# A change to a kernel

A Trainium2 kernel in raw Bass. Each change is traced through the code before it is run; then its result is given, and at the end why.

## The inputs

From the reference program:

~~~python
kernel_name = 'mk_gnn_ffn_d1_gnn_r32_29fac0'
~~~

The reference program's inputs, by name, type and shape:

~~~text
x: float32 [3125, 256]
src: int32 [50000]
dst: int32 [50000]
edge_weight: float32 [50000]
L0_gnn_W: float32 [256, 256]
L0_gnn_b: float32 [256]
L0_ffn_sW1: float32 [256, 256]
L0_ffn_sb1: float32 [256]
L0_ffn_sW2: float32 [256, 128]
L0_ffn_sb2: float32 [128]
L0_ffn_sW3: float32 [128, 256]
L0_ffn_sb3: float32 [256]
L0_ffn_eW1: float32 [4, 256, 128]
L0_ffn_eb1: float32 [4, 128]
L0_ffn_eW2: float32 [4, 128, 64]
L0_ffn_eb2: float32 [4, 64]
L0_ffn_eW3: float32 [4, 64, 256]
L0_ffn_eb3: float32 [4, 256]
L0_ffn_gW: float32 [256, 4]
L0_ffn_gb: float32 [4]
~~~

## The kernel

This version passes the check below. Parts that the changes do not touch are left out, as marked.

~~~python
from collections import namedtuple
from contextlib import ExitStack
import concourse.bass as bass
from concourse import mybir
P = 128
F32 = mybir.dt.float32
BF16 = mybir.dt.bfloat16
I32 = mybir.dt.int32
ALU = mybir.AluOpType
ACT = mybir.ActivationFunctionType
AX_X = mybir.AxisListType.X
LN_EPS = 1e-5
N_NODES, N_EDGES, D = 3125, 50000, 256
KD = D // P
N_TILES = -(-N_NODES // P)
TAIL = N_NODES - (N_TILES - 1) * P
PAIR = 2 * P
N_CHUNKS = -(-N_EDGES // P)
WHOLE = TAIL // 16 * 16
TAIL_EDGES = N_EDGES - (N_CHUNKS - 1) * P
STEP = 8
COLS = 392
E = 4
H1 = 6
PARTS = 3
BIAS_AT = 32
SPLIT = 2 + PARTS
MIXED = BIAS_AT * (PARTS - 1) + PARTS * (E + 1)
GEN = 4
MARGIN = 28
HALF = P // 2
G_TILES = 18
G_NODES = G_TILES * P + HALF
G_CHUNKS = -(-(G_NODES + MARGIN) // STEP)
SLOT = 32
TRIPLE = 3
BATCH = 12
QUADS = 3
LAST = TRIPLE * 2
N_BATCHES = G_CHUNKS // BATCH + 1
assert G_CHUNKS % BATCH == 0
BASES = G_CHUNKS // TRIPLE
BELOW = MARGIN
RAW_BATCHES = 3
RING = 3
KEEP = 6
ROW_SLOTS = RING * BATCH
WIN = 5
HI = N_TILES
GROUP = 4
BLOCK = 16
STEPS_A, STEPS_B, LOOK = 7, 8, 12
THRESH = STEPS_A * STEPS_B
PADDED = 408
FAR = 1.0e6
Unit = namedtuple("Unit", "kind i tile T tok at")
GATHERED = [Unit("G", 0, 0, 1, P, 0)]
GATHERED += [Unit("G", i, 2 * i - 1, 2, PAIR, (2 * i - 1) * P) for i in range(1, 9)]
GATHERED += [Unit("G", 9, 17, 1, P, 17 * P), Unit("G", 10, G_TILES, 1, HALF, G_TILES * P)]
DENSE = [Unit("D", v, G_TILES + 1 + 2 * v, 2, min(PAIR, N_NODES - G_NODES - v * PAIR), G_NODES + v * PAIR)
         for v in range(3)]
WINDOWS = [-(-u.tok // WIN) for u in DENSE]
LOADED = [-(-n // GROUP) * GROUP for n in WINDOWS]
REC0 = [sum(LOADED[:v]) for v in range(len(DENSE))]
N_WINDOWS = sum(LOADED)
LAST_PAD = N_NODES - 1 + WIN
CHECK0 = G_NODES // STEP - 5
N_CHECK = N_CHUNKS - CHECK0
assert N_EDGES == N_NODES * P // STEP and max(WINDOWS) < THRESH
def first_chunk(b):
    return b * BATCH if b < N_BATCHES - 1 else G_CHUNKS - LAST
def chunk_at(b, pos):
    order = [TRIPLE * g + i for i in range(TRIPLE) for g in range(4)]
    order = [j for j in order if j < batch_size(b)]
    return order[pos]
def batch_size(b):
    return LAST if b == N_BATCHES - 1 else min(BATCH, first_chunk(b + 1) - first_chunk(b))
def quad(b, i):
    return [(pos, chunk_at(b, pos)) for pos in range(batch_size(b)) if chunk_at(b, pos) % TRIPLE == i]
def reach(b):
    return STEP * (batch_size(b) - 1) + 2 * MARGIN + STEP
def batches_of(u):
    lo, hi = u.at, u.at + u.tok
    return [b for b in range(N_BATCHES)
            if STEP * first_chunk(b) - BELOW < hi and STEP * first_chunk(b) - BELOW + reach(b) > lo]
def first_tile(b):
    return (STEP * first_chunk(b) - BELOW) // P
def merges_of(u):
    return [(t, [b for b in batches_of(u) if 0 <= u.tile + t - first_tile(b) < 2]) for t in range(u.T)]
assert all((STEP * first_chunk(b) - BELOW) % P + reach(b) <= 2 * P for b in range(N_BATCHES))
assert all(first_tile(b) == b - 1 - b // 4 for b in range(N_BATCHES))
def users_of(b):
    return [u for u in GATHERED if b in batches_of(u)]
GROUPS = [(v, g) for v in range(len(DENSE)) for g in range(-(-WINDOWS[v] // GROUP))]
BLOCKS = [(v, t0, min(BLOCK, LOADED[v] - t0)) for v in range(len(DENSE))
          for t0 in range(0, LOADED[v], BLOCK)]
def block_of(v, g):
    return [(w, t0 // BLOCK) for w, t0, _ in BLOCKS].index((v, g * GROUP // BLOCK))
BANKS = 2
EARLY, FORE = 2, 2
STATS_BEHIND = 3
UNIT_ORDER = "G0 G1 G2 D0 G3 G4 D1 G5 G6 D2 G7 G8 G9 G10"
RANKS = {"open": 4, "near": 0.05, "behind": 1.0, "dve_behind": 0.23, "act_behind": 0.2,
         "hurry": 8.6, "batch": 0.82, "rawturn": 1.05, "rawlin": -5.76, "merge": 3.16,
         "windows": -3.12, "built": 1.56, "rowstd": 1.6, "rawxt": 5.57, "rawout": 2.29,
         "low": 7.71, "select": 2.6, "select_late": 15.71, "place": 5.0, "records": 5.15,
         "onehot": 6.14, "rowstats": -6.58, "rowshifts": -2.9}
BUILD_RANKS = (0.05, -0.22, -14.06)
MULT_RANKS = (22.93, 20.7, 20.28)
GATHER_US = 1.262
COLD_AFTER, COLD = 1.9, 3.5
TABLE_OF = {"std": "std", "rowstd": "std", "ex": "ex", "gex": "ex"}
TABLE_LOAD = 1.35
def schedule():
    lag = {"pe": 0.35, "act": 0.12, "dve": 0.12, "sp": 2.2}
    free = {"pe": 40.3, "act": 43.9, "dve": 40.8, "sp": 53.0}
    order = {e: [] for e in free}
    held, cold = "std", 0.0
    done, units, left = {("load", 0): 26.0, ("load", 1): 40.0, ("records", 0): 33.5, ("select", 0): 40.5, ("place", 0): 40.8}, [], {}
    done.update({("begin", v): 28.5 for v in range(1, len(DENSE))})
    done.update({("onehot", k): 35.0 + 1.5 * k for k in range(EARLY)})
    done.update({("low", k): 42.0 + 1.9 * k for k in range(EARLY)})
    open_units = []
    named = {f"{u.kind}{u.i}": u for u in GATHERED + DENSE}
    waiting = [named[name] for name in UNIT_ORDER.split()]
    nxt = {"batch": 0, "windows": 0, "select": 1, "place": 1, "build": 0, "built": 0, "onehot": EARLY, "low": EARLY,
           "records": 1, "mult": 0, "load": FORE, "store": 0, "rowstats": 1, "rowstd": 1, "rowshifts": 1,
           "rawturn": 0, "rawxt": 0, "rawlin": 0, "rawout": 0}
    mults = [(v, h) for v in range(len(DENSE)) for h in range(HI)]
    last_build = [max(k for k, (w, _) in enumerate(GROUPS) if w == v) for v in range(len(DENSE))]
    gathered = {}
    def at(*item):
        return done.get(item)
    def land(b):
        if b not in gathered:
            if b < RAW_BATCHES:
                gathered[b] = 6.0 + 1.254 * BATCH * (b + 1)
            else:
                before = gathered_end(b - 1)
                freed = at("batch", b - RING) if b >= RING else 0.0
                if before is None or freed is None:
                    return None
                gathered[b] = max(before, freed) + GATHER_US * batch_size(b)
        return gathered[b]
    def gathered_end(b):
        return max(39.5, 4.0 + 1.254 * BATCH * RAW_BATCHES) if b < RAW_BATCHES else land(b)
    def placed(batches):
        raw = [at("rawout", b) for b in batches if b < RAW_BATCHES]
        return needs(at("windows", batches[-1]), *raw)
    def needs(*times):
        return None if any(t is None for t in times) else max((0.0,) + times)
    def unit_steps(u):
        q, T, half = units.index(u), u.T, max(0.42, u.tok / PAIR)
        one = units[q - 1] if q else None
        two = units[q - 2] if q > 1 else None
        def of(step, other=None):
            return at(step, other or u)
        def prior(step, other):
            return at(step, other) if other else 0.0
        if u.kind == "G":
            mine = batches_of(u)
            older = [w for w in units[:q] if w.kind == "G"] if u != GATHERED[-1] else [DENSE[-1]]
            summed = lambda: of("merge")
            first = [("pe", "merge", sum(0.43 * len(b) for _, b in merges_of(u)),
# ... lines 165 to 169 left out
        return first + [
            ("dve", "bias", 0.1 + 0.28 * T, lambda: needs(0.0 if u.kind == "D" else of("merge"), prior("bias", one))),
            ("dve", "residual", 0.2 + 0.7 * T,
             lambda: needs(summed(), of("bias"), prior("residual", one), prior("finish", two))),
            ("act", "std", 0.3, lambda: needs(of("residual"))),
            ("dve", "norm", 0.2 + 0.33 * T, lambda: needs(of("std"), prior("turn", one))),
            ("pe", "turn", 0.3 * T, lambda: needs(of("norm"), prior("turned", one))),
            ("act", "xt", 0.55 * half + 0.06, lambda: needs(of("turn"), prior("l1c", one))),
# ... lines 178 to 198 left out
        ]
    def fixed(engine):
        out = []
        def offer(ready, rank, item, took):
            if ready is not None:
                out.append((ready, rank, item, took))
# ... lines 205 to 223 left out
        if engine == "act":
# ... lines 225 to 234 left out
            if i < len(GROUPS):
                offer(needs(at("build", i - RING) if i >= RING else 0.0, at("records", block_of(*GROUPS[i]))),
                      RANKS["low"], ("low", i), 1.93)
            r = nxt["rowstd"]
            if r < RAW_BATCHES:
                offer(at("rowstats", r), RANKS["rowstd"], ("rowstd", r), 0.3)
            r = nxt["rawxt"]
            if r < RAW_BATCHES:
                offer(at("rawturn", r), RANKS["rawxt"], ("rawxt", r), 0.4)
            r = nxt["rawout"]
            if r < RAW_BATCHES:
                offer(at("rawlin", r), RANKS["rawout"], ("rawout", r), 0.4)
        if engine == "dve":
            i = nxt["select"]
            if i < N_BATCHES:
                t = needs(at("batch", i - RING) if i >= RING else 0.0,
                          at("rowshifts", i) if i < RAW_BATCHES else 0.0)
                if t is not None and (i < RAW_BATCHES or land(i) is not None):
                    hurry = i < RAW_BATCHES or max(t, free["dve"]) > land(i) - RANKS["hurry"]
                    offer(t, RANKS["select" if hurry else "select_late"], ("select", i), 1.15)
            i = nxt["place"]
            if i < nxt["select"]:
                late = [at("merge", u) for u in users_of(i - KEEP)] if i >= KEEP else []
                offer(needs(*late), RANKS["place"], ("place", i), 0.35)
            i = nxt["records"]
            if i < len(BLOCKS):
                offer(at("load", i), RANKS["records"], ("records", i), 0.8)
            i = nxt["onehot"]
            if i < len(GROUPS):
                offer(needs(at("build", i - RING) if i >= RING else 0.0, at("records", block_of(*GROUPS[i]))),
                      RANKS["onehot"], ("onehot", i), 0.85)
            r = nxt["rowstats"]
            if r < RAW_BATCHES:
                offer(needs(at("onehot", r * STATS_BEHIND), land(r)), RANKS["rowstats"], ("rowstats", r), 4.95)
            r = nxt["rowshifts"]
            if r < RAW_BATCHES:
                offer(at("rowstd", r), RANKS["rowshifts"], ("rowshifts", r), 0.45)
        if engine == "sp":
            i = nxt["load"]
            if i < len(BLOCKS):
                v, _, n = BLOCKS[i]
                offer(needs(at("begin", v) if v else 0.0), 1, ("load", i), 0.72 * n)
            i = nxt["store"]
            if i < len(units):
                offer(at("finish", units[i]), 0, ("store", i), 0.2)
        return out
    def offers(engine):
        out, behind = fixed(engine), RANKS.get(engine + "_behind", RANKS["behind"])
        for rank, u in enumerate(open_units):
            for step in left[u]:
                if step[0] == engine:
                    ready = step[3]()
                    if ready is not None:
                        out.append((ready, rank * behind + (RANKS["merge"] if step[1] == "merge" else 0.0),
                                    (step[1], u), step[2]))
                    if engine == "pe" or step[1] not in ("h1a", "h1b", "h1", "ex", "gex"):
                        break
        return out
    while waiting or open_units or nxt["store"] < len(units):
        while waiting and len(open_units) < RANKS["open"]:
            u = waiting.pop(0)
            units.append(u)
            open_units.append(u)
            left[u] = unit_steps(u)
        best = None
        for engine in free:
            found = [(max(r, free[engine] + (TABLE_LOAD if TABLE_OF.get(item[0], held) != held else 0.0)),
                      rank, item, took) for r, rank, item, took in offers(engine)]
            if found:
                begin = min(f[0] for f in found)
                pick = min((f for f in found if f[0] <= begin + RANKS["near"]), key=lambda f: (f[1], f[0]))
                if best is None or pick[0] < best[1][0]:
                    best = engine, pick
        engine, (begin, _, item, took) = best
        if engine == "pe":
            if begin - free["pe"] > COLD_AFTER:
                cold = begin + COLD
            took += min(took, max(0.0, cold - begin) / 2)
        free[engine] = begin + took
        done[item] = free[engine] + lag[engine]
        order[engine].append(item)
        name, of = item[0], item[1]
        held = TABLE_OF.get(name, held)
        if name in nxt:
            nxt[name] += 1
        for u in open_units:
            left[u] = [s for s in left[u] if (s[1], u) != item]
        open_units = [u for u in open_units if left[u]]
    return order, units
ORDER, UNITS = schedule()
class WorkingSet:
    pass
def build(nc, x, src, src_tail, dst, dst_tail, nxt, nxt_tail, wgt, wgt_tail, rec, gnn_wt, gnn_b, sw1,
          ew1, b1, sw2, ew2, b2, sw3, ew3, b3, gate_w, gate_b, out, force_general=False):
    table = nc.dram_tensor("normalised_rows", [N_TILES * P, D], F32)
    assert len(UNITS) == len(GATHERED) + len(DENSE)
    assert any(unit.tok == PAIR for unit in UNITS[:UNITS.index(DENSE[-1])])
    assert UNITS.index(DENSE[-1]) < UNITS.index(GATHERED[-1])
    with ExitStack() as ctx:
        def sb(name, shape, dt=F32):
            return ctx.enter_context(nc.sbuf_tensor(name, shape, dt))
        def bank(name):
            return ctx.enter_context(nc.psum_tensor(name, [P, 512], F32))
        def sem(name):
            return ctx.enter_context(nc.semaphore(name))
        x_sb = sb("x_sb", [P, N_TILES, D])
        xn_all = sb("xn_all", [P, N_TILES, D])
        stats0 = sb("stats0", [P, N_TILES, 6])
        mv0 = sb("mv0", [P, N_TILES, 2])
        std0 = sb("std0", [P, N_TILES])
        rstd0 = sb("rstd0", [P, N_TILES])
        row_stats = sb("row_stats", [P, ROW_SLOTS, 6])
        row_mv = sb("row_mv", [P, ROW_SLOTS, 2])
        row_std = sb("row_std", [P, ROW_SLOTS])
        row_rstd = sb("row_rstd", [P, ROW_SLOTS])
        row_w = sb("row_w", [P, ROW_SLOTS])
        raw_t = sb("raw_t", [P, KD, P])
        eps = sb("eps", [P, 1])
        zero = sb("zero", [P, 1])
        src_first = sb("src_first", [P, RAW_BATCHES * BATCH], I32)
# ... lines 355 to 372 left out
        smaller = sb("smaller", [P, THRESH, LOOK])
        smaller_n = sb("smaller_n", [P, len(DENSE), THRESH])
        begin_f = sb("begin_f", [P, len(DENSE), THRESH])
        begin_i = sb("begin_i", [P, len(DENSE), THRESH], I32)
        rows = sb("rows", [P, ROW_SLOTS, D])
        select = sb("select", [P, RING, BATCH, SLOT])
# ... lines 379 to 388 left out
        after = sb("after", [P, N_WINDOWS])
# ... lines 390 to 395 left out
        ident = sb("ident", [P, P])
# ... lines 397 to 401 left out
        before = sb("before", [P, E, E])
        gnn_wt_sb = sb("gnn_wt_sb", [P, KD, D])
# ... lines 404 to 422 left out
        u.std = [sb(f"std_{k}", [P, 2]) for k in range(2)]
# ... lines 424 to 455 left out
        window_ps = bank("window_ps")
        build_ps = bank("build_ps")
        agg_ps = ctx.enter_context(nc.psum_tensor("agg_ps", [P, KD, 512], F32))
# ... lines 459 to 462 left out
        def by_half(t):
            return t[:, :].rearrange("p (k n) -> p k n", k=2)
        LG = 0
        MT = P
# ... lines 467 to 515 left out
        s_begin = sem("s_begin")
# ... lines 517 to 528 left out
        s_windows = sem("s_windows")
# ... lines 530 to 551 left out
        N_LOADS = 13
        block = ctx.enter_context(nc.Block())
        def built_in(k):
            return dense_ps if k % BANKS else build_ps
        def rows_of(unit):
            return [min(unit.tok - t * P, P) for t in range(unit.T)]
        def rest_of(unit):
            rest = unit.tok % P
            return [(lo, hi) for lo, hi in ((0, rest // 16 * 16), (rest // 16 * 16, rest)) if hi > lo]
        def stores_of(unit):
            return (unit.tok >= P) + len(rest_of(unit))
        def stores_before(n):
            return sum(stores_of(unit) for unit in UNITS[:n])
        def gathered_before(n):
            return sum(unit.kind == "G" for unit in UNITS[:n])
        def sums_of(unit):
            return gathered_ps if unit.kind == "G" and unit != GATHERED[-1] else dense_ps
        def last_before(u, kind):
            return max([0] + [n + 1 for n, w in enumerate(UNITS[:UNITS.index(u)]) if w.kind == kind])
        def rows_wait(b, i):
            return 16 * sum(len(quad(c, i)) for c in range(b % RING, b + 1, RING))
        @block.sync
        def _(sp):
            sp.dma_start(src_first[:, :], src[:, 0:RAW_BATCHES * BATCH]).then_inc(s_first_src, 16)
            sp.dma_start(dst_i[:, CHECK0:N_CHUNKS - 1], dst[:, CHECK0:N_CHUNKS - 1]).then_inc(s_dense_edges, 16)
            for g, (t0, n) in enumerate(groups):
# ... lines 578 to 583 left out
                else:
                    sp.wait_ge(s_pad, 1)
                    for lo, hi in ((0, WHOLE), (WHOLE, TAIL)):
                        sp.dma_start(x_sb[lo:hi, t0, :],
                                     x[t0 * P + lo:t0 * P + hi, :]).then_inc(s_x[g], 16)
            sp.dma_start(nxt_i[:, 0:N_CHECK - 1], nxt[:, CHECK0:N_CHUNKS - 1]).then_inc(s_nxt, 16)
            sp.dma_start(src_all[:, 0:N_CHUNKS - 1], src).then_inc(s_src, 16)
            sp.dma_start(w_all[:, 0:N_CHUNKS - 1], wgt).then_inc(s_wgt, 16)
            def load(dst_ap, src_ap):
                sp.dma_start(dst_ap, src_ap).then_inc(s_w, 16)
            def load_records(i):
                v, t0, n = BLOCKS[i]
                if t0 == 0:
                    sp.wait_ge(s_begin_i, v + 1)
                with sp.Fori(0, n, GROUP) as t:
                    _, begins = nc.values_load_multi_w_load_instructions(
                        begin_i[0:1, v, bass.ds(t + t0, GROUP)], engines=[sp.engine], min_val=0,
                        max_val=N_EDGES - P, skip_runtime_bounds_check_because=
                        "VectorE takes the minimum with the last begin, and counts are not negative")
                    for k, at in enumerate(begins):
                        sp.dma_start(records[:, bass.ds(t + (REC0[v] + t0 + k), 1), :].rearrange(
                            "p t c -> p (t c)"), rec[bass.ds(at, P), :]).then_inc(s_records[i], 16)
            def load_linear():
                sp.dma_start(gnn_b_sb[:, :], gnn_b.to_broadcast([P, D])).then_inc(s_linear, 16)
# ... lines 608 to 623 left out
            def store(n):
                unit = UNITS[n]
                sp.wait_ge(s["y"], n + 1)
                whole, at = unit.tok // P, unit.at
                if whole:
                    sp.dma_start(out[at:at + whole * P, :].rearrange("(t p) d -> p t d", p=P),
                                 u.y[:, 0:whole, :]).then_inc(s_out, 16)
                for lo, hi in rest_of(unit):
                    sp.dma_start(out[at + whole * P + lo:at + whole * P + hi, :],
                                 u.y[lo:hi, whole, :]).then_inc(s_out, 16)
            def load_shifted():
                for unit in DENSE:
                    whole = unit.tok // P
                    sp.dma_start(x_sb[:, unit.tile:unit.tile + whole, :],
                                 x[unit.at:unit.at + whole * P, :].rearrange("(t p) d -> p t d", p=P)
                                 ).then_inc(s_shifted, 16)
                    for lo, hi in rest_of(unit):
                        sp.dma_start(x_sb[lo:hi, unit.tile + whole, :],
                                     x[unit.at + whole * P + lo:unit.at + whole * P + hi, :]
                                     ).then_inc(s_shifted, 16)
# ... lines 644 to 658 left out
        def _(pool):
            pool.iota(starts[:, :], pattern=[[STEP, COLS]], base=-MARGIN, channel_multiplier=0,
                      allow_small_or_imprecise_dtypes=True).then_inc(s_const, 1)
            pool.iota(iota[:, :], pattern=[[1, PAIR]], base=0, channel_multiplier=0,
                      allow_small_or_imprecise_dtypes=True).then_inc(s_const, 1)
            pool.iota(part[:, :], pattern=[[0, 1]], base=0, channel_multiplier=1,
                      allow_small_or_imprecise_dtypes=True).then_inc(s_const, 1)
            pool.iota(batch_at[:, :, :], pattern=[[3 * P, 7], [P, 4]], base=-P, channel_multiplier=0,
                      allow_small_or_imprecise_dtypes=True).then_inc(s_const, 1)
            pool.wait_ge(s_filled, 3)
            pool.affine_select(out=ident[:, :], in_=ident[:, :], compare_op=ALU.not_equal, fill=1.0,
# ... lines 670 to 718 left out
        def _(act):
            last_chunk = slice(N_CHUNKS - 1, N_CHUNKS)
            act.dma_start(gnn_wt_sb[:, :, :], gnn_wt.rearrange("(k p) n -> p k n", p=P)).then_inc(s_wt, 16)
            act.wait_ge(s_pad, 1)
            act.dma_start(dst_i[0:TAIL_EDGES, last_chunk], dst_tail).then_inc(s_dense_edges, 16)
# ... lines 724 to 726 left out
            def store_table(g):
                t0, n = groups[g]
                act.wait_ge(s_normed, sum(h <= g for h, _, _ in pairs))
                act.dma_start(table[t0 * P:(t0 + n) * P, :].rearrange("(t p) d -> p t d", p=P),
                              xn_all[:, t0:t0 + n, :]).then_inc(s_table, 16)
            def row_deviation(b):
                c = slice(b * BATCH, (b + 1) * BATCH)
                act.wait_ge(s_row_var, b + 1)
                act.activation(row_std[:, c], row_mv[:, c, 1], ACT.Sqrt,
                               bias=eps[:, :]).then_inc(s_row_std, 1)
            def deviations(g):
                t0, n = groups[g]
                r = P if n == 4 else TAIL
                act.wait_ge(s_var0, g + 1)
                act.activation(std0[0:r, t0:t0 + n], mv0[0:r, t0:t0 + n, 1], ACT.Sqrt,
                               bias=eps[0:r, :]).then_inc(s_std0, 1)
            def copy_x(p):
                _, _, n = pairs[p]
                act.wait_ge(s_x_turned, p + 1)
                if p >= 3:
                    act.wait_ge(s_product, p - 2)
                act.activation(x_t[:, p % 3, :, 0:n * P], by_half(u.hid_ps[p % 2])[:, :, 0:n * P],
                               ACT.Copy).then_inc(s_x_copied, 1)
            def scale_product(p):
                g, t0, n = pairs[p]
                r = P if n == 2 else TAIL
                act.wait_ge(s_product, p + 1)
                act.wait_ge(s_rstd0, g + 1)
                for i in range(n):
                    last = act.activation(xn_all[0:r, t0 + i, :],
                                          product_ps[p % 3][0:r, i * D:(i + 1) * D], ACT.Identity,
                                          bias=zero[0:r, :], scale=rstd0[0:r, t0 + i:t0 + i + 1])
                last.then_inc(s_normed, 1)
# ... lines 760 to 773 left out
            DEVIATIONS = (0, 2, 3, 5, 6, 7, 9)
# ... lines 775 to 788 left out
            def copy_windows(b):
                full = P if batch_size(b) == BATCH else SLOT * len(quad(b, 0))
                act.wait_ge(s_used[b % RING * QUADS + QUADS - 1], b // RING + 1)
                if b >= KEEP:
                    act.wait_ge(s_merged, 1 + max(unit.i for unit in users_of(b - KEEP)))
                act.activation(windows[0:full, b % KEEP, :], window_ps[0:full, 0:D],
                               ACT.Copy).then_inc(s_windows, 1)
            def copy_raw_turned(b):
                act.wait_ge(s_raw_turned, b + 1)
                act.activation(raw_t[:, :, :], u.tok_ps[:, 0:D].rearrange("p (k n) -> p k n", k=KD),
                               ACT.Copy).then_inc(s_raw_xt, 1)
            def copy_raw_product(b):
                act.wait_ge(s_raw_lin, b + 1)
                act.activation(windows[:, b % KEEP, :], u.tok_ps[:, D:2 * D], ACT.Copy).then_inc(s_raw_out, 1)
            def copy_built(k):
                v, g = GROUPS[k]
                n = min(GROUP, WINDOWS[v] - g * GROUP)
                act.wait_ge(s_built, k + 1)
                if v and g == 0:
                    act.wait_ge(s_multiplied, v)
                at = g * GROUP * WIN
                act.activation(
                    dense[:, :, at:at + n * WIN].rearrange("p h (w n) -> p w h n", n=WIN),
                    built_in(k)[:, 0:n * HI * WIN].rearrange("p (w h n) -> p w h n", w=n, h=HI),
                    ACT.Copy).then_inc(s_build_copied, 1)
            def deviation(q):
                T, n = UNITS[q].T, q + 1
                act.wait_ge(s["var"], n)
                act.activation(u.std[q % 2][:, 0:T], u.mv[q % 2][:, 0:T, 1], ACT.Sqrt,
                               bias=eps[:, :]).then_inc(s["std"], 1)
            def copy_turned(q):
                tok, n = UNITS[q].tok, q + 1
                act.wait_ge(s["turned"], n)
                if q:
                    act.wait_ge(s_l1[2], q)
                act.activation(u.xt[:, :, 0:tok], by_half(u.mid_ps)[:, :, 0:tok],
                               ACT.Copy).then_inc(s["xt"], 1)
            def gates_exp(q):
                T, n = UNITS[q].T, q + 1
                act.wait_ge(s["low"], n)
                act.activation(u.ex[:, 0:T, :], u.low[:, 0:T, :], ACT.Exp).then_inc(s["ex"], 1)
            def weights_exp(q):
                T, n = UNITS[q].T, q + 1
                act.wait_ge(s["glow"], n)
                act.activation(u.gex[:, 0:T, :], u.glow[:, 0:T, :], ACT.Exp).then_inc(s["gex"], 1)
            def relu1(q, k):
                tok, n = UNITS[q].tok, q + 1
                if k == 0 and q:
                    act.wait_ge(s["l2"], q)
                act.wait_ge(s_l1[k], n)
                for m in (2 * k, 2 * k + 1):
                    last = act.activation(u.h1[:, m, 0:tok],
                                          by_half(u.hid_ps[k % 2])[:, m % 2, 0:tok],
                                          ACT.Relu, bias=b1_sb[:, m:m + 1])
                last.then_inc(s[("h1a", "h1b", "h1")[k]], 1)
            def relu2(q):
                tok, n = UNITS[q].tok, q + 1
                act.wait_ge(s["l2"], n)
                if q:
                    act.wait_ge(s["end"], q)
                act.activation(u.h2[:, 0, 0:tok], u.hid_ps[1][:, 0:tok], ACT.Relu,
                               bias=b2_sb[:, 0:1])
                for k in range(2):
                    last = act.activation(u.h2[:, 1 + k, 0:tok],
                                          by_half(u.hid_ps[0])[:, k, 0:tok],
                                          ACT.Relu, bias=b2_sb[:, 1 + k:2 + k])
                last.then_inc(s["h2"], 1)
# ... lines 856 to 894 left out
        def _(pe):
            def count(v):
                pe.wait_ge(s_smaller_n, v + 1)
                pe.matmul(window_ps[:, D + v * THRESH:D + (v + 1) * THRESH], ones[:, :],
                          smaller_n[:, v, :], start=True, stop=True).then_inc(s_counted, 1)
            def turn_x(p):
                g, t0, n = pairs[p]
                if t0 == groups[g][0]:
                    pe.wait_ge(s_x[g], 16 if groups[g][1] == 4 else 32)
                if p >= 2:
                    pe.wait_ge(s_x_copied, p - 1)
                for i in range(n):
                    for k in range(KD):
                        last = pe.transpose(by_half(u.hid_ps[p % 2])[:, k, i * P:(i + 1) * P],
                                            x_sb[:, t0 + i, k * P:(k + 1) * P], ident[:, :])
                last.then_inc(s_x_turned, 1)
# ... lines 911 to 923 left out
            def edge_bases():
                pe.wait_ge(s_edge, 1)
                pe.matmul(u.tok_ps[:, 0:BASES], top_row[:, :],
                          dst_f[:, 0:BASES * TRIPLE:TRIPLE], start=True, stop=True)
                for g in range(4):
                    last = pe.matmul(u.mid_ps[SLOT * g:SLOT * (g + 1), 0:N_BATCHES - 1], top_row[:, 0:SLOT],
                                     dst_f[:, TRIPLE * g:BASES * TRIPLE:BATCH], start=True, stop=True)
                for g in range(4):
                    at = first_chunk(N_BATCHES - 1) + TRIPLE * g
                    last = pe.matmul(u.mid_ps[SLOT * g:SLOT * (g + 1), N_BATCHES - 1:N_BATCHES],
                                     top_row[:, 0:SLOT], dst_f[:, at:at + 1], start=True, stop=True)
                last.then_inc(s_base, 1)
# ... lines 936 to 943 left out
            for p in range(len(pairs)):
# ... lines 945 to 955 left out
                elif p == 10:
                    pe.wait_ge(s_fault, 1)
                    pe.transpose(u.mid_ps[0:1, 0:P], fault[:, :], ident[:, :]).then_inc(s_fault_t, 1)
            pe.wait_ge(s_flag, 1)
            def select_batch(b):
                pe.wait_ge(s_select, b + 1)
                if b:
                    pe.wait_ge(s_windows, b)
                if b == 0:
                    pe.wait_ge(s_begin, len(DENSE))
                for i in range(QUADS):
                    pe.wait_ge(s_rows[b % RING * QUADS + i], rows_wait(b, i))
                for i in range(QUADS):
                    for pos, j in quad(b, i):
                        g = j // TRIPLE
                        final = i == TRIPLE - 1
                        last = pe.matmul(window_ps[SLOT * g:SLOT * (g + 1), 0:D],
                                         select[:, b % RING, j, :],
                                         rows[:, b % RING * BATCH + pos, :], start=(i == 0), stop=final)
                    last.then_inc(s_used[b % RING * QUADS + i], 1)
            def turn_raw(b):
                pe.wait_ge(s_windows, b + 1)
                if b:
                    pe.wait_ge(s_raw_out, b)
                for k in range(KD):
                    last = pe.transpose(u.tok_ps[:, k * P:(k + 1) * P],
                                        windows[:, b % KEEP, k * P:(k + 1) * P], ident[:, :])
                last.then_inc(s_raw_turned, 1)
            def multiply_raw(b):
                pe.wait_ge(s_raw_xt, b + 1)
                for k in range(KD):
                    last = pe.matmul(u.tok_ps[:, D:2 * D], raw_t[:, k, :], gnn_wt_sb[:, k, :],
                                     start=(k == 0), stop=(k == KD - 1))
                last.then_inc(s_raw_lin, 1)
            def merge(n):
                unit = UNITS[n]
                mine = batches_of(unit)
                pe.wait_ge(s_windows, mine[-1] + 1)
                pe.wait_ge(s_place, mine[-1] + 1)
                if mine[0] < RAW_BATCHES:
                    pe.wait_ge(s_raw_out, min(mine[-1] + 1, RAW_BATCHES))
                if unit.i == 0:
                    pe.wait_ge(s_normed, len(pairs))
                else:
                    pe.wait_ge(s["x1"], last_before(unit, "D" if unit == GATHERED[-1] else "G"))
                for t, batches in merges_of(unit):
                    for b in batches:
                        full = P if batch_size(b) == BATCH else SLOT * len(quad(b, 0))
                        at = (unit.tile + t - first_tile(b)) * P
                        last = pe.matmul(sums_of(unit)[:, t * D:(t + 1) * D],
                                         place[0:full, b % KEEP, at:at + P],
                                         windows[0:full, b % KEEP, :],
                                         start=(b == batches[0]), stop=(b == batches[-1]))
                last.then_inc(s_merged, 1)
            def build_group(k):
# ... lines 1011 to 1017 left out
                if v and k % BANKS:
                    pe.wait_ge(s["x1"], last_before(DENSE[v], "D"))
                width = HI * WIN
                for j in range(min(GROUP, WINDOWS[v] - g * GROUP)):
# ... lines 1022 to 1025 left out
            def multiply(v, h):
                if h == 0:
                    pe.wait_ge(s_build_copied, sum(w <= v for w, _ in GROUPS))
                    if v:
                        pe.wait_ge(s["x1"], last_before(DENSE[v], "D"))
                for t, r in enumerate(rows_of(DENSE[v])):
                    last = pe.matmul(dense_ps[0:r, t * D:(t + 1) * D], dense[:, h, t * P:t * P + r],
                                     xn_all[:, h, :], start=(h == 0 and t == 0),
                                     stop=(h == HI - 1 and t == DENSE[v].T - 1), skip_group_check=True)
                if h == HI - 1:
                    last.then_inc(s_multiplied, 1)
            def turn(q):
                pe.wait_ge(s["xn"], q + 1)
                if q:
                    pe.wait_ge(s["mixt"], q)
                for t in range(UNITS[q].T):
                    for k in range(KD):
                        last = pe.transpose(u.mid_ps[:, k * PAIR + t * P:k * PAIR + (t + 1) * P],
                                            u.xn[:, t, k * P:(k + 1) * P], ident[:, :])
                last.then_inc(s["turned"], 1)
            def logits(q):
                if q == 0:
                    pe.wait_ge(s_w, 16 * N_LOADS)
                pe.wait_ge(s["xt"], q + 1)
                for t, r in enumerate(rows_of(UNITS[q])):
                    for k in range(KD):
                        last = pe.matmul(u.mid_ps[0:r, LG + t * E:LG + (t + 1) * E],
                                         u.xt[:, k, t * P:t * P + r], gate_w_sb[:, k, :],
                                         start=(k == 0), stop=(k == KD - 1))
                last.then_inc(s["logits"], 1)
# ... lines 1056 to 1068 left out
            def layer2(q):
                tok = UNITS[q].tok
                pe.wait_ge(s["h1"], q + 1)
                for k in range(KD):
                    pe.matmul(u.hid_ps[1][:, 0:tok], sw2_sb[:, k, :], u.h1[:, k, 0:tok],
                              start=(k == 0), stop=(k == KD - 1))
                for e in range(E):
                    low = 64 * (e % 2)
                    last = pe.matmul(by_half(u.hid_ps[0])[low:low + 64, e // 2, 0:tok],
                                     ew2_sb[:, e, :], u.h1[:, 2 + e, 0:tok], start=True, stop=True)
                last.then_inc(s["l2"], 1)
            def turn_gates(q):
                pe.wait_ge(s["parts"], SPLIT * (q + 1))
                if q == 0:
                    pe.wait_ge(s_filled, 4)
                for t in range(UNITS[q].T):
                    last = pe.transpose(mid_b[0:MIXED, 2 * MT + t * P:2 * MT + (t + 1) * P],
                                        u.parts[:, t, :, :].rearrange("p j n -> p (j n)")[:, 0:MIXED],
                                        ident_b[:, :])
                last.then_inc(s["mix_turned"], 1)
            def spread(q, in_order=True):
                tok = UNITS[q].tok
                pe.wait_ge(s["mixt"], q + 1)
                if q:
                    pe.wait_ge(s["y"], q)
                else:
                    pe.wait_ge(s_bias_part, 4)
                if q == 0 and in_order:
                    pe.wait_ge(s_raw_out, RAW_BATCHES)
                for k in range(2):
                    last = pe.matmul(by_half(u.tok_ps)[:, k, 0:tok],
                                     owner[0:MIXED, 2 * k:2 * k + 2, :].rearrange("p e n -> p (e n)"),
                                     u.mix_t[0:MIXED, 0:tok], start=True, stop=True)
                last.then_inc(s["spread"], 1)
            def layer3(q):
                pe.wait_ge(s["mixed"], q + 1)
                for t, r in enumerate(rows_of(UNITS[q])):
                    o = u.tok_ps[0:r, t * D:(t + 1) * D]
                    c = slice(t * P, t * P + r)
                    pe.matmul(o, u.h2[:, 0, c], sw3_sb[:, :], start=True, stop=False)
                    for k in range(2):
                        pe.matmul(o, u.h2[:, 1 + k, c], ew3_sb[:, k, :], start=False, stop=False)
                    last = pe.matmul(o, u.mix_t[0:MIXED, c], b3_parts[0:MIXED, :], start=False, stop=True)
                last.then_inc(s["end"], 1)
            with pe.If(pe.value_load(flag[0:1, 0:1], min_val=0, max_val=1)):
                for name, what, *more in ORDER["pe"]:
                    q = UNITS.index(what) if what in UNITS else what
                    if name == "batch":
                        select_batch(q)
                    elif name == "merge":
                        merge(q)
                    elif name == "build":
                        build_group(q)
                    elif name == "mult":
                        multiply(q, more[0])
                    elif name == "rawturn":
                        turn_raw(q)
                    elif name == "rawlin":
                        multiply_raw(q)
                    elif name == "turn":
                        turn(q)
                    elif name == "l1a":
                        logits(q)
                        layer1(q, 0)
                    elif name == "l1b":
                        layer1(q, 1)
                    elif name == "l1c":
                        layer1(q, 2)
                    elif name == "l2":
                        layer2(q)
                    elif name == "tgt":
                        turn_gates(q)
                    elif name == "spr":
                        spread(q)
                    else:
                        layer3(q)
            with pe.Else():
                pe.wait_ge(s_normed, len(pairs))
                with pe.Fori(0, COLS // GEN) as g:
                    for j in range(GEN):
                        pe.wait_ge(s_gen_rows[j], 16 * (g + 1))
                    pe.sem_inc(s_held["pe"], 1)
                    with pe.Fori(0, N_TILES) as t:
                        step = g * N_TILES + t + 1
                        pe.wait_ge(s_gen_sel, step)
                        for j in range(GEN):
                            last = pe.matmul(gathered_ps[:, 0:D], gen_select[:, j, :], rows[:, j, :],
                                             start=(j == 0), stop=(j == GEN - 1))
                        last.then_inc(s_gen_sum, 1)
                for q in range(len(UNITS)):
                    turn(q)
                    logits(q)
# ... lines 1161 to 1168 left out
        def _(dve):
            dve.memset(ident[:, :], 0.0).then_inc(s_filled, 1)
            dve.memset(before[:, :, :], 1.0).then_inc(s_filled, 1)
            dve.memset(owner_f[:, :, :], 1.0).then_inc(s_filled, 1)
# ... lines 1173 to 1189 left out
            def statistics(g):
                t0, n = groups[g]
                r = P if n == 4 else TAIL
                dve.wait_ge(s_x[g], 16 if n == 4 else 32)
                for t in range(t0, t0 + n):
                    last = dve.bn_stats(stats0[0:r, t, :], x_sb[0:r, t, :])
                last.then_inc(s_stats0, 1)
                dve.wait_ge(s_stats0, g + 1)
                for t in range(t0, t0 + n):
                    last = dve.bn_aggr(mv0[0:r, t, :], stats0[0:r, t, :])
                last.then_inc(s_var0, 1)
            def reciprocals(g):
                t0, n = groups[g]
                r = P if n == 4 else TAIL
                dve.wait_ge(s_std0, g + 1)
                dve.reciprocal(rstd0[0:r, t0:t0 + n], std0[0:r, t0:t0 + n]).then_inc(s_rstd0, 1)
            def centre_weights():
                dve.wait_ge(s_wt_sum, 1)
                dve.scalar_tensor_tensor(
                    out=gnn_wt_sb[:, :, :], in0=u.tok_ps[:, 0:D].unsqueeze(1).to_broadcast([P, KD, D]),
                    scalar=-1.0 / D, in1=gnn_wt_sb[:, :, :], op0=ALU.mult,
                    op1=ALU.add).then_inc(s_centred, 1)
            def rulers():
                dve.wait_ge(s_const, 4)
                dve.tensor_scalar(steps5[:, :], iota[:, 0:THRESH], float(WIN), None,
                                  ALU.mult).then_inc(s_steps5, 1)
                dve.tensor_scalar(slots[:, :], iota[:, 0:SLOT], (SLOT - 1) / 2, None, ALU.subtract)
                for g in range(4):
                    quarter = slice(SLOT * g, SLOT * (g + 1))
                    last = dve.tensor_scalar(in_window[quarter, :], part[quarter, :],
                                             float(-SLOT * g), None, ALU.add)
                last.then_inc(s_ruler, 1)
            def dense_edge_floats():
                dve.wait_ge(s_dense_edges, 16 * 2)
                dve.tensor_copy(dst_f[:, CHECK0:N_CHUNKS],
                                dst_i[:, CHECK0:N_CHUNKS]).then_inc(s_dense_edge, 1)
            def edge_floats():
                dve.wait_ge(s_edges, 16)
                dve.tensor_copy(dst_f[:, 0:CHECK0], dst_i[:, 0:CHECK0]).then_inc(s_edge, 1)
# ... lines 1229 to 1248 left out
            def begin_windows(v):
                first = DENSE[v].at
                skipped = float(P * (first // STEP - 4))
                dve.wait_ge(s_counted, len(DENSE) if v else 1)
                dve.scalar_tensor_tensor(
                    out=begin_f[:, v, :].rearrange("p (a b) -> p a b", a=STEPS_A),
                    in0=iota[:, 0:STEPS_A].unsqueeze(2).to_broadcast([P, STEPS_A, STEPS_B]),
                    scalar=float(P * 5),
                    in1=window_ps[:, D + v * THRESH:D + (v + 1) * THRESH].rearrange(
                        "p (a b) -> p a b", a=STEPS_A),
                    op0=ALU.mult, op1=ALU.add).then_inc(s_begin, 1)
                dve.wait_ge(s_begin, v + 1)
                dve.tensor_scalar(begin_i[:, v, :], begin_f[:, v, :], skipped, float(N_EDGES - P),
                                  ALU.add, ALU.min).then_inc(s_begin_i, 1)
            def edge_places():
                dve.wait_ge(s_edge, 1)
# ... lines 1265 to 1275 left out
            def edge_faults():
# ... lines 1277 to 1290 left out
                dve.tensor_reduce(faults[:, 0:1], away[:, 0:N_CHUNKS], AX_X, ALU.max,
                                  apply_absolute_value=True).then_inc(s_check, 1)
                dve.tensor_reduce(faults[:, 3:4], crowded[:, 0:N_CHECK - 1], AX_X, ALU.max)
                dve.wait_ge(s_check, 5)
                dve.tensor_reduce(faults[:, 2:3], falling, AX_X, ALU.max).then_inc(s_check, 1)
                dve.wait_ge(s_check, 6)
                dve.tensor_scalar(faults[:, 0:1], faults[:, 0:1], MARGIN + 3.5, None, ALU.subtract)
                dve.tensor_scalar(faults[:, 1:2], faults[:, 1:2], (SLOT - 1) / 2, None,
                                  ALU.subtract).then_inc(s_check, 1)
                dve.wait_ge(s_check, 8)
                dve.tensor_reduce(fault[:, :], faults[:, :], AX_X, ALU.max).then_inc(s_fault, 1)
            def choose_path():
                dve.wait_ge(s_fault_t, 1)
                dve.tensor_reduce(worst[:, :], u.mid_ps[0:1, 0:P], AX_X, ALU.max).then_inc(s_worst, 1)
                dve.wait_ge(s_worst, 1)
                dve.tensor_scalar(flag[:, :], worst[:, :], -1.0e9 if force_general else 0.25, None,
                                  ALU.is_lt).then_inc(s_flag, 1)
            def row_statistics(b):
                for i in range(QUADS):
                    dve.wait_ge(s_rows[b * QUADS + i], rows_wait(b, i))
                    for pos, j in quad(b, i):
                        last = dve.bn_stats(row_stats[:, b * BATCH + j, :], rows[:, b * BATCH + pos, :])
                last.then_inc(s_row_stats, 1)
                dve.wait_ge(s_row_stats, b + 1)
                for j in range(b * BATCH, (b + 1) * BATCH):
                    last = dve.bn_aggr(row_mv[:, j, :], row_stats[:, j, :])
                last.then_inc(s_row_var, 1)
            def row_shifts(b):
                c = slice(b * BATCH, (b + 1) * BATCH)
                dve.wait_ge(s_row_std, b + 1)
                dve.reciprocal(row_rstd[:, c], row_std[:, c]).then_inc(s_row_rstd, 1)
                dve.wait_ge(s_row_rstd, b + 1)
                if b == 0:
                    dve.wait_ge(s_wgt, 16 * 2)
                dve.tensor_tensor(row_w[:, c], w_all[:, c], row_rstd[:, c], ALU.mult).then_inc(s_row_w, 1)
            rulers()
            dve.wait_ge(s_const, 5)
            dve.tensor_copy(ident_b[:, :], ident[:, :]).then_inc(s_filled, 1)
            dense_edge_floats()
            centre_weights()
# ... lines 1331 to 1372 left out
            def placement(b):
                if b >= KEEP:
                    dve.wait_ge(s_merged, 1 + max(unit.i for unit in users_of(b - KEEP)))
                if b == 0:
                    dve.wait_ge(s_posn, 1)
                dve.tensor_scalar(place[:, b % KEEP, :], iota[:, :], posn[:, b:b + 1], None,
                                  ALU.is_equal).then_inc(s_place, 1)
# ... lines 1380 to 1419 left out
            def add_bias(q):
                unit = UNITS[q]
                if q == 0:
                    dve.wait_ge(s_linear, 16)
                    dve.wait_ge(s_x_turned, len(pairs))
                if unit.kind == "D" and unit.i == 0:
                    dve.wait_ge(s_shifted, 16 * sum(stores_of(v) for v in DENSE))
                xq = x_sb[:, unit.tile:unit.tile + unit.T, :]
                dve.tensor_tensor(xq, xq, gnn_b_sb[:, :].unsqueeze(1).to_broadcast([P, unit.T, D]),
                                  ALU.add).then_inc(s_resid, 1)
# ... lines 1430 to 1449 left out
            def normalise(q):
                T, n, x1 = UNITS[q].T, q + 1, u.x1[q % 2]
                dve.wait_ge(s["std"], n)
                dve.reciprocal(u.rstd[q % 2][:, 0:T], u.std[q % 2][:, 0:T]).then_inc(s["rstd"], 1)
                dve.wait_ge(s["rstd"], n)
                if q:
                    dve.wait_ge(s["turned"], q)
                for t in range(T):
                    last = dve.tensor_scalar(u.xn[:, t, :], x1[:, t, :], u.mv[q % 2][:, t, 0:1],
                                             u.rstd[q % 2][:, t:t + 1], ALU.subtract, ALU.mult)
                last.then_inc(s["xn"], 1)
            def wide(v, T):
                return v[:, 0:T].unsqueeze(2).to_broadcast([P, T, E])
            def route(q):
                T, n = UNITS[q].T, q + 1
                R = slice(0, P), slice(0, T)
# ... lines 1466 to 1470 left out
                dve.wait_ge(s["logit"], n)
                dve.tensor_reduce(u.top[R], u.logit[R], AX_X, ALU.max).then_inc(s["top"], 1)
                dve.wait_ge(s["top"], n)
                dve.tensor_tensor(u.low[R], u.logit[R], wide(u.top, T),
                                  ALU.subtract).then_inc(s["low"], 1)
            def rank(q):
                T, n = UNITS[q].T, q + 1
                R = slice(0, P), slice(0, T)
# ... lines 1479 to 1485 left out
                dve.wait_ge(s["gate"], n)
                dve.tensor_reduce(u.gtop[R], u.gate[R], AX_X, ALU.max).then_inc(s["gtop"], 1)
                a = u.gate[R].unsqueeze(3).to_broadcast(two)
                b = u.gate[R].unsqueeze(2).to_broadcast(two)
# ... lines 1490 to 1499 left out
                dve.tensor_tensor(u.ahead[R], u.ahead[R], u.tied[R],
                                  ALU.add).then_inc(s["order"], 1)
                dve.wait_ge(s["order"], n)
                dve.tensor_reduce(u.rank[R], u.ahead[R], AX_X, ALU.add).then_inc(s["rank"], 1)
            def split_biases():
# ... lines 1505 to 1521 left out
            def mix(q):
                T, n = UNITS[q].T, q + 1
                R = slice(0, P), slice(0, T)
# ... lines 1525 to 1553 left out
            def keep_turned(q):
                tok = UNITS[q].tok
                dve.wait_ge(s["mix_turned"], q + 1)
                if q:
                    dve.wait_ge(s["end"], q)
                dve.tensor_copy(u.mix_t[0:MIXED, 0:tok], mid_b[0:MIXED, 2 * MT:2 * MT + tok]
                                ).then_inc(s["mixt"], 1)
            def weigh(q):
                tok = UNITS[q].tok
                dve.wait_ge(s["h2"], q + 1)
                dve.wait_ge(s["spread"], q + 1)
                dve.tensor_tensor(u.h2[:, 1:3, 0:tok], u.h2[:, 1:3, 0:tok],
                                  by_half(u.tok_ps)[:, :, 0:tok], ALU.mult).then_inc(s["mixed"], 1)
            def finish(q):
                T = UNITS[q].T
                dve.wait_ge(s["end"], q + 1)
                if q:
                    dve.wait_ge(s_out, 16 * stores_before(q))
                dve.tensor_tensor(u.y[:, 0:T, :], by_half(u.tok_ps)[:, 0:T, :], u.x1[q % 2][:, 0:T, :],
                                  ALU.add).then_inc(s["y"], 1)
# ... lines 1574 to 1655 left out
def kernel(x, src, dst, edge_weight, L0_gnn_W, L0_gnn_b, L0_ffn_sW1, L0_ffn_sb1, L0_ffn_sW2,
# ... lines 1657 to 1661 left out
    def chunks(a):
        a = np.asarray(a)
        whole = (N_CHUNKS - 1) * P
        return a[:whole].reshape(N_CHUNKS - 1, P).T, a[whole:].reshape(TAIL_EDGES, 1)
    def row(a):
        return np.asarray(a).reshape(1, -1)
    src, dst, edge_weight = np.asarray(src), np.asarray(dst), np.asarray(edge_weight)
    nxt = np.concatenate([dst[1:], dst[-1:]])
# ... lines 1670 to 1685 left out
    for name, a in zip(names, laid):
        a = np.ascontiguousarray(a)
        arrays[f"in_{name}"] = a
        args.append(nc.dram_tensor(f"in_{name}", a.shape, mybir.dt.from_np(a.dtype),
                                   kind="ExternalInput").ap())
    out = nc.dram_tensor("out", (N_NODES, D), F32, kind="ExternalOutput").ap()
# ... lines 1692 to 1694 left out
~~~

## The check

Each version is built for the chip and then run in the instruction-level simulator with its race detector on. The run must end, and the outputs must be finite and agree with the reference within bounds. A version can fail by a data race, a semaphore race, a deadlock, NaN or inf, wrong values, a read of memory that it has not written, or a refusal by the build. The simulator fills memory that was never written with NaN and refuses most reads of bytes that still belong to an earlier tile. The race detector takes semaphore waits and drains, with what follows from them, as order. Queue order serves between TensorE's matmuls and transposes, except in the row-tile case below; on another engine it does not order a compute instruction's write after an earlier compute instruction's read, whatever the distance. It also counts as data races, when nothing orders them, two engines on one PSUM bank and 32-partition quadrant, reads included; two matmuls from different row tiles of one tiling mode into one bank and quadrant; and two Pool instructions in which different Q7 cores both read or both write the same 16 partitions, the cores being counted from each operand's start partition. A wait on an engine's compute instruction covers its earlier compute instructions. Most reads of SBUF or PSUM bytes last written under another tensor's name are refused, padding included.

## Change 1, to the kernel above

~~~diff
--- before.py
+++ after.py
@@ -108,14 +108,14 @@
 BUILD_RANKS = (0.05, -0.22, -14.06)
 MULT_RANKS = (22.93, 20.7, 20.28)
 GATHER_US = 1.262
-COLD_AFTER, COLD = 1.9, 3.5
+FILL_FROM, FILL_US, FILL_LEFT = 0.7, 0.44, 0.25
 TABLE_OF = {"std": "std", "rowstd": "std", "ex": "ex", "gex": "ex"}
 TABLE_LOAD = 1.35
 def schedule():
     lag = {"pe": 0.35, "act": 0.12, "dve": 0.12, "sp": 2.2}
     free = {"pe": 40.3, "act": 43.9, "dve": 40.8, "sp": 53.0}
     order = {e: [] for e in free}
-    held, cold = "std", 0.0
+    held = "std"
     done, units, left = {("load", 0): 26.0, ("load", 1): 40.0, ("records", 0): 33.5, ("select", 0): 40.5, ("place", 0): 40.8}, [], {}
     done.update({("begin", v): 28.5 for v in range(1, len(DENSE))})
     done.update({("onehot", k): 35.0 + 1.5 * k for k in range(EARLY)})
@@ -306,10 +306,8 @@
                 if best is None or pick[0] < best[1][0]:
                     best = engine, pick
         engine, (begin, _, item, took) = best
-        if engine == "pe":
-            if begin - free["pe"] > COLD_AFTER:
-                cold = begin + COLD
-            took += min(took, max(0.0, cold - begin) / 2)
+        if engine == "pe" and begin - free["pe"] > FILL_FROM:
+            order["pe"].append(("fill", nxt["batch"], int((begin - free["pe"] - FILL_LEFT) / FILL_US)))
         free[engine] = begin + took
         done[item] = free[engine] + lag[engine]
         order[engine].append(item)
@@ -1110,11 +1108,19 @@
                         pe.matmul(o, u.h2[:, 1 + k, c], ew3_sb[:, k, :], start=False, stop=False)
                     last = pe.matmul(o, u.mix_t[0:MIXED, c], b3_parts[0:MIXED, :], start=False, stop=True)
                 last.then_inc(s["end"], 1)
+            def fill(batches, n):
+                pe.wait_ge(s_begin, len(DENSE))
+                if batches:
+                    pe.wait_ge(s_windows, batches)
+                for _ in range(n):
+                    pe.matmul(window_ps[:, D:2 * D], ident[:, :], gnn_wt_sb[:, 0, :], start=True, stop=True)
             with pe.If(pe.value_load(flag[0:1, 0:1], min_val=0, max_val=1)):
                 for name, what, *more in ORDER["pe"]:
                     q = UNITS.index(what) if what in UNITS else what
                     if name == "batch":
                         select_batch(q)
+                    elif name == "fill":
+                        fill(what, more[0])
                     elif name == "merge":
                         merge(q)
                     elif name == "build":
~~~

### Trace

1. The diff, hunk by hunk.
 - Constants: `COLD_AFTER, COLD` go; `FILL_FROM, FILL_US, FILL_LEFT = 0.7, 0.44, 0.25` come.
 - `schedule()`: `cold` disappears from the initial state.
 - Pick step: the cold surcharge on `took` for TensorE goes. A tuple `("fill", nxt["batch"], int(...))` is put in `order["pe"]` before the picked item when the modelled gap exceeds 0.7.
 - TensorE block: a new `fill(batches, n)` waits on `s_begin` and `s_windows`, and writes `window_ps[:, D:2 * D]` from `ident` and `gnn_wt_sb`. The dispatch loop gains a `fill` arm.

2. Names and parsing. Is `cold` still used anywhere? Both printed uses are removed together. A fill tuple such as `("fill", 4, 2)` meets `for name, what, *more`, giving what=4 and more=[2]. `what in UNITS` compares an int with namedtuples and is false, so q=4; the arm passes `what, more[0]`. The count is at least int(0.45/0.44)=1. The `elif` stands before `else: layer3(q)`, so no fill falls into `layer3`. Only `order["pe"]` receives the tuple, and `done` and `nxt` are not touched by it.

3. Operand legality. The output is window_ps columns 256..511 of 512 fp32, bytes 1024..2047 of one 2 KiB bank. Stationary is `ident` [128,128]; moving is `gnn_wt_sb[:, 0, :]` [128,256] fp32, below 512 columns. All partitions line up and output goes to PSUM. Legal.

4. Are the inputs written and ordered? `turn_x` on this queue already transposes with `ident`. `gnn_wt_sb` arrives by the `s_wt` DMA and is rewritten once by `centre_weights`, which increments `s_centred`. `multiply_x`, where TensorE would wait on it, is left out. `multiply_raw` in the same branch reads `gnn_wt_sb[:, k, :]` with only `s_raw_xt` printed. Before the branch, TensorE waits `s_flag`; DVE sets the flag in `choose_path`, and `centre_weights()` is printed right after `dense_edge_floats()`, while `choose_path` needs the fault transposed at p == 10 of the product loop. That is later on DVE if the left-out call list keeps it after the printed calls. A wait on `s_flag` then covers the earlier DVE write. No later writer is printed.

5. Does fill destroy live data? Columns D..D+168 hold the three 56-wide counts from `count(v)`. Their reader is `begin_windows`: its first instruction reads `window_ps[:, D + v * THRESH:...]` and increments `s_begin`. Its second reads `begin_f` and `iota` is not in PSUM either. Fill waits `s_begin` ≥ 3, so all three PSUM reads are complete. Overwrite and bank sharing with DVE are both closed by `pe.wait_ge(s_begin, len(DENSE))`.

6. Bank sharing with ScalarE. `copy_windows(b)` reads `window_ps[0:full, b % KEEP]`'s source, columns 0:D of the same bank. Correction: the source is `window_ps[0:full, 0:D]`; `b % KEEP` indexes the destination. Either way it is the same bank and quadrants as fill. The Trainium skill's PSUM page says two engines on one bank × quadrant collide even at disjoint columns, so ordering is needed both ways.
 - Fill ahead of batch 0: nxt["batch"]=0, no copy can have started, since copy 0 waits `s_used` from `select_batch(0)`, later on TensorE.
 - Fill after batch 7: nxt["batch"]=8, so fill waits `s_windows` ≥ 8, copies 0..7 complete. Copy 8 waits `s_used` of the last quad of batch 8, issued after fill, and that wait covers fill.
 - Fill after batch 25: the wait is 26, all copies complete.
 - Is the count off by one when the picked item is itself a batch? The append precedes `nxt[name] += 1`, so for item batch 8 the value is 8: batches 0..7. Right.

7. Accumulation state. `start=True` clears the written bits of the whole bank, columns 0:D included. Is a window group ever open then? `select_batch` issues its i=0,1,2 matmuls in one call and ends with stop on i==2; fill is only placed between whole items. The next batch starts with `start=(i == 0)`. Cleared bits do not clear data, and the data was copied anyway. Sums intact.

8. TensorE against itself. Fill uses all 128 rows; the select matmuls contract 128 rows into 32-wide column tiles; no different row tiles meet. Queue order serves between them.

9. Can the new wait deadlock? The new edge is fill before item X waiting for copy b-1. A cycle needs a ScalarE item Y ahead of copy b-1 that depends on X. In the model, copy b-1 is offered once batch b-1 is done (plus 0.35) and, for `b - 1 >= KEEP`, the merges of `users_of(b - 1 - KEEP)` are done too. X begins more than 0.7 after TensorE is free, so Y is ready only after that. On ScalarE, "windows" has rank -3.12; the others are unit steps ≥ 0, low 7.71, rowstd 1.6, rawxt 5.57, rawout 2.29. It needs no table load. So once ready, it is picked ahead of any such Y.

10. The other cycle: copy b-1 itself waits for `s_merged` of `users_of(b - 1 - KEEP)`. Could X be that merge? Take copy 25: it needs users of batch 19, whose nodes are 1796..1947, units G7 and G8. G8 spans 1920..2175, touching batches 19..22. Its merge is ready when copy 22 is, while batch 25 lands about 15.1+7.6+7.6 = 30 µs later. A middle case: copy 12 needs users of batch 6 (nodes 548..699), unit G2 (384..639) and G3 (640..895), with G3 ending at batch 9; three batches, 45 µs, remain. The merge would have to be held back that long with TensorE then idle. Unit order holds G7's residual behind D2's, so a late D2 could delay merge G8; but a late D2 would mostly mean TensorE busy with `mult`, giving no gap. The exact order cannot be formed: parts of `fixed` and `unit_steps` are left out. Remaining as a small risk.

11. The `s_begin` wait as a hang: `select_batch(0)` has the same wait, and the begins come from DVE after `s_counted`, raised by `count` before the branch. Nothing after fill feeds it.

12. The removed surcharge shifts modelled times and so the orders on all engines. Resource waits in the emitters, such as `s["x1"]`, `s_merged` and `s["end"]`, use counts rather than times, and the schedule only picks items whose modelled predecessors are done. A wait missing from the left-out model lines cannot be judged; printed ones such as `placed`, `prior` and the merge dependence of `place` are modelled.

13. Semaphores: `s_windows` and `s_begin` get increments from one engine each, one per call, in queue order; more waits on them cannot be met ambiguously. In the `Else` branch nothing changes.

14. Weighing. The riskiest access is the fill write into the bank that ScalarE reads; `pe.wait_ge(s_windows, batches)` with `batches` taken before the increment closes it, and `s_begin` closes the DVE side. Fill results are read by nobody. What is left is a possible order cycle through a late merge, which the batch spacing makes unlikely. The forecast is that it passes.

Verdict before the run: it passes the check (chance of passing: 83 in 100).

### Result

The version passed the check. It also gave the right result on a Trainium2 chip.

## Why change 1 passed

A near version failed with a data race:

~~~text
PsumBankConflict: PSUM bank conflict (core 0): Activation READ(window_ps) and the earlier PE WRITE(window_ps) both use PSUM bank 0, partitions 0-31, and nothing orders them: the earlier instruction is PE instruction #132 and engine Activation is only synchronized with PE instructions through #127.
Prior Instruction I-3525 :  PE Matmult wait:S[s_begin]>=3 out=[dt.float32@window_ps_set+256:[[512, 128], [1, 256]]] in=[dt.float32@gnn_wt_sb_set:[[512, 128], [1, 256]], dt.float32@ident_set:[[128, 128], [1, 128]]] start_tensor_calc=True stop_tensor_calc=True tile_size=(128, 128) tile_position=(0, 0) 
[cut]
~~~

From that version to this one:

~~~diff
--- before.py
+++ after.py
@@ -308,5 +308,5 @@
         engine, (begin, _, item, took) = best
         if engine == "pe" and begin - free["pe"] > FILL_FROM:
-            order["pe"].append(("fill", int((begin - free["pe"] - FILL_LEFT) / FILL_US)))
+            order["pe"].append(("fill", nxt["batch"], int((begin - free["pe"] - FILL_LEFT) / FILL_US)))
         free[engine] = begin + took
         done[item] = free[engine] + lag[engine]
@@ -1109,6 +1109,8 @@
                     last = pe.matmul(o, u.mix_t[0:MIXED, c], b3_parts[0:MIXED, :], start=False, stop=True)
                 last.then_inc(s["end"], 1)
-            def fill(n):
+            def fill(batches, n):
                 pe.wait_ge(s_begin, len(DENSE))
+                if batches:
+                    pe.wait_ge(s_windows, batches)
                 for _ in range(n):
                     pe.matmul(window_ps[:, D:2 * D], ident[:, :], gnn_wt_sb[:, 0, :], start=True, stop=True)
@@ -1119,5 +1121,5 @@
                         select_batch(q)
                     elif name == "fill":
-                        fill(what)
+                        fill(what, more[0])
                     elif name == "merge":
                         merge(q)
~~~

The easiest place to break was the PSUM bank that the new matmul shares with ScalarE. `fill` writes `window_ps[:, D:2 * D]`, while `copy_windows` reads `window_ps[0:full, 0:D]`. The columns are disjoint, but the bank and partitions are the same. The check states the rule that two engines on one bank and 32-partition quadrant conflict unless ordered, and the Trainium skill's PSUM page describes the same collision at disjoint columns.

`copy_windows(b)` waits on `s_used`, which the matmuls of `select_batch(b)` increment, and from batch `KEEP` on also on `s_merged`, for the merges that used batch `b - KEEP`. A fill issued after that batch and those merges lies beyond these waits, so something else has to order fill and copy; in this kernel the fill itself waits for the copy. `pe.wait_ge(s_windows, batches)` does so. The tuple takes `nxt["batch"]` before `nxt[name] += 1`, so it counts exactly the batches already issued. The next copy needs a later `select_batch`, whose `s_used` increment covers the fill.

The near version had only the `s_begin` wait. Its message shows a fill, PE instruction #132, writing `window_ps_set+256`, and an Activation read of `window_ps` synchronized only through #127. The reader is likely `copy_windows`.

The counts in the same columns are safe because `pe.wait_ge(s_begin, len(DENSE))` follows all three reads in `begin_windows`. `start=True` clears written bits bank-wide, but `select_batch` closes its groups within one call.

The trace in hindsight. The forecast was right. Step 6 decided it: the `s_windows` wait and the count taken before the increment order fill and copy in both directions; step 5 closed the VectorE reads and step 7 the open groups. No conclusion is proved false, but the list of ScalarE ranks in step 9 leaves out `built`, 1.56, which `copy_built` serves; it is also above -3.12, so the argument of that step is unchanged. Recounted: 26 batches, so the last possible wait is 26; batch 19 covers nodes 1796 to 1947 and G8 uses batches 19 to 22; from batch 23 to 25 the model adds 15.1 + 7.6 + 7.6, about 30. Steps 9, 10 and 12 rested partly on left-out lines of `fixed` and `unit_steps`, step 4 on the left-out `multiply_x` and call list, step 11 on left-out calls of `count`. The passing run settles the doubt of steps 10 and 12 for this schedule: no order cycle and no missing wait appeared.

To carry over. When filler matmuls are added to a PSUM bank and 32-partition quadrant that another engine reads, even at other columns, check that each filler and each such read are ordered one way or the other, for instance the filler waiting for the reads of the work issued before it, and later reads waiting on the filler or on a matmul issued after it.
